# A change to a kernel

A Trainium2 kernel in raw Bass. Each change is traced through the code before it is run; then its result is given, and at the end why.

## The inputs

From the reference program:

~~~python
kernel_name = 'mk_decoder_preln_d1_seqx_r8_ec0aa5'
~~~

The reference program's inputs, by name, type and shape:

~~~text
x: float32 [2, 256, 256]
ctx_2048: float32 [2, 512, 256]
mask_BxS2_bk0: bool [2, 512]
L0_attn_Wq: float32 [256, 256]
L0_attn_bq: float32 [256]
L0_attn_Wk: float32 [256, 256]
L0_attn_bk: float32 [256]
L0_attn_Wv: float32 [256, 256]
L0_attn_bv: float32 [256]
L0_attn_Wo: float32 [256, 256]
L0_attn_bo: float32 [256]
L0_ffn_router_weight: float32 [16, 256]
L0_ffn_router_bias: float32 [16]
L0_ffn_gate_up_proj: float32 [16, 256, 512]
L0_ffn_gate_up_proj_bias: float32 [16, 512]
L0_ffn_down_proj: float32 [16, 256, 256]
L0_ffn_down_proj_bias: float32 [16, 256]
~~~

## The kernel

This version passes the check below. Parts that the changes do not touch are left out, as marked.

~~~python
import math
from contextlib import ExitStack
import concourse.bass as bass
from concourse import mybir
F32 = mybir.dt.float32
F32R = mybir.dt.float32r
BF16 = mybir.dt.bfloat16
U8 = mybir.dt.uint8
ALU = mybir.AluOpType
ACT = mybir.ActivationFunctionType
AX = mybir.AxisListType
P = 128
B, S, D = 2, 256, 256
M = 512
H, DH = 16, 16
E, F = 16, 256
TOP_K = 4
T = B * S
NC = T // P
QC = S // P
KD = D // P
KM = M // P
HG = 4
NG = H // HG
G8 = P // DH
BLK = 3
HP = 32
EPS = 1e-5
ALPHA, LIMIT = 1.702, 7.0
GLU_MAX = LIMIT / (1.0 + math.exp(-ALPHA * LIMIT))
NEG = -1e30
GU = 2 * F * KD
DW = D * KD
def decoder_layer(nc, x_d, ctx_d, ctxT_d, wqkv_d, wo_d, params_d, rows_d, mask_d, dbias_d, we_d, out_d):
    ctx = ExitStack()
    with ctx:
        def sb(name, shape, dt=F32):
            return ctx.enter_context(nc.sbuf_tensor(name, shape, dt))
        def sem(name):
            return ctx.enter_context(nc.semaphore(name))
        PS = ctx.enter_context(nc.psum_tensor("PS", [P, 8, 512], F32))
        x = sb("x", [P, NC, D])
        ctx_sb = sb("ctx_sb", [P, B * KM, D])
        ctxT = sb("ctxT", [P, B * KD, M])
        wqkv = sb("wqkv", [P, 3, KD, D])
        wo = sb("wo", [P, KD, D])
        params = sb("params", [P, 4 + 4 * E + KD * E])
        rows = sb("rows", [P, 2 * D + E])
        mask8 = sb("mask8", [1, B * M], U8)
        dbias = sb("dbias", [E, D])
        raw_g = [sb(f"raw_g{i}", [P, GU]) for i in range(2)]
        raw_w = [sb(f"raw_w{i}", [P, DW]) for i in range(2)]
        bq, bk = params[:, 0:2], params[:, 2:4]
        gub = params[:, 4:4 + 4 * E].rearrange("p (e g m) -> p e g m", e=E, g=2)
        routerT = params[:, 4 + 4 * E:].rearrange("p (k e) -> p k e", k=KD)
        bv_b, bo_b, rb_b = rows[:, 0:D], rows[:, D:2 * D], rows[:, 2 * D:]
        ident = sb("ident", [P, P])
        ident_bf = sb("ident_bf", [P, P], BF16)
        causal = sb("causal", [P, P], BF16)
        headmask = sb("headmask", [P, G8])
        parity = sb("parity", [P, 2])
        ones_bf = sb("ones_bf", [1, P], BF16)
        warm = sb("warm", [P, 512], BF16)
        half = sb("half", [P, NC])
        ones_f = sb("ones_f", [P, E])
        one1 = sb("one1", [1, P])
        xb = sb("xb", [P, NC, D])
        xn = sb("xn", [P, NC, D])
        xT = sb("xT", [P, KD, T])
        kT = sb("kT", [P, KD, T])
        qpar = sb("qpar", [P, KD, 2, T])
        vp = sb("vp", [P, NC, H, HP])
        pr = sb("pr", [P, 2, 2, BLK * P])
        pt = sb("pt", [P, 2, HG, BLK, P])
        nmax = sb("nmax", [P, 2, 2, QC])
        osum = sb("osum", [P, NG, T])
        rsum = sb("rsum", [P, QC, H])
        att = sb("att", [P, NC, D])
        attT = sb("attT", [P, KD, T])
        x2 = sb("x2", [P, NC, D])
        x3 = sb("x3", [P, NC, D])
        stats = sb("stats", [P, NC, 6])
        mv = sb("mv", [P, NC, 2])
        ve = sb("ve", [P, NC])
        rstd = sb("rstd", [P, NC])
        maskf = sb("maskf", [1, B * M])
        pen = sb("pen", [1, B * M], BF16)
        valid1 = sb("valid1", [1, B])
        valid = sb("valid", [P, B])
        xmax = sb("xmax", [P, NC])
        xscale = sb("xscale", [P, NC])
        xbias = sb("xbias", [P, NC])
        xsum = sb("xsum", [P, NC])
        xrec = sb("xrec", [P, NC])
        xrv = sb("xrv", [P, NC])
        logits = sb("logits", [P, NC, E])
        top8 = sb("top8", [P, NC, 8])
        gt = sb("gt", [P, NC, E])
        eq = sb("eq", [P, NC, E])
        rank = sb("rank", [P, NC, E])
        need = sb("need", [P, NC])
        cnt = sb("cnt", [P, NC])
        within = sb("within", [P, NC, E])
        sel_eq = sb("sel_eq", [P, NC, E])
        sel = sb("sel", [P, NC, E])
        dlog = sb("dlog", [P, NC, E])
        elog = sb("elog", [P, NC, E])
        esel = sb("esel", [P, NC, E])
        etot = sb("etot", [P, NC])
        erec = sb("erec", [P, NC])
        score = sb("score", [P, NC, E])
        scoreT = sb("scoreT", [E, T])
        XH = sb("XH", [P, KD, T], F32R)
        XL = sb("XL", [P, KD, T], F32R)
        WHg = [sb(f"WHg{i}", [P, KD, 2, F], F32R) for i in range(2)]
        WLg = [sb(f"WLg{i}", [P, KD, 2, F], F32R) for i in range(2)]
        WHd = [sb(f"WHd{i}", [P, KD, D], F32R) for i in range(2)]
        WLd = [sb(f"WLd{i}", [P, KD, D], F32R) for i in range(2)]
        HH = [sb(f"HH{i}", [P, KD, T], F32R) for i in range(2)]
        HL = [sb(f"HL{i}", [P, KD, T], F32R) for i in range(2)]
        bup1 = sb("bup1", [P, E, 2])
        kh, kl = ([X[0][:, m, :] for m in range(KD)] for X in (HH, HL))
        qh, ql = ([X[1][:, m, :].rearrange("p (r b q) -> p r b q", r=2, b=B) for m in range(KD)] for X in (HH, HL))
        q2 = [qpar[:, m, :, :].rearrange("p r (b c q) -> p r b c q", b=B, c=QC)[:, :, :, QC - 1, :] for m in range(KD)]
        keys_flat = qpar[:, :, :, :].rearrange("p k r t -> p (k r t)")
        pt_flat = pt[:, :, :, :, :].rearrange("p s h c q -> p (s h c q)")
        xp = [keys_flat[:, i * M:(i + 1) * M] for i in range(2)]
        xpt = [keys_flat[:, (2 + i) * M:(3 + i) * M].rearrange("p (c q) -> p c q", q=P) for i in range(2)]
        glu, upc, hid = (pt_flat[:, i * KD * T:(i + 1) * KD * T].rearrange("p (m t) -> p m t", m=KD) for i in range(3))
        acc = x3
        qkv_in = [sem(f"w{n}_in") for n in "qkv"]
        x_in = [sem(f"x_in{c}") for c in range(NC)]
        param_in, row_in, ctx_in, ctxT_in, wo_in, mask_in, dbias_in = (
            sem(n) for n in ("param_in", "row_in", "ctx_in", "ctxT_in", "wo_in", "mask_in", "dbias_in"))
        raw_g_in = [sem(f"raw_g_in{i}") for i in range(2)]
        raw_w_in = [sem(f"raw_w_in{i}") for i in range(2)]
        const_step, xb_done, ident_done, warm_done = (sem(n) for n in ("const_step", "xb_done", "ident_done", "warm_done"))
        dve_step = sem("dve_step")
        bn_done, stat_done, rstd_done, xn_done = sem("bn_done"), sem("stat_done"), sem("rstd_done"), sem("xn_done")
        lnT_done = sem("lnT_done")
        xT_done = [sem(f"xT_done{b}") for b in range(B)]
        attT_done = [sem(f"attT_done{b}") for b in range(B)]
        q_ps, k_ps, v_ps = sem("q_ps"), sem("k_ps"), sem("v_ps")
        q_done, k_done, v_done = sem("q_done"), sem("k_done"), sem("v_done")
        parity_done, mask_done = sem("parity_done"), sem("mask_done")
        sc_done, max_done, exp_done, pT_done = sem("sc_done"), sem("max_done"), sem("exp_done"), sem("pT_done")
        pt_done = [sem(f"pt_done{j}") for j in range(2)]
        av_done, o_done = sem("av_done"), sem("o_done")
        back_done, att_done, proj_done = (sem(n) for n in ("back_done", "att_done", "proj_done"))
        pen_done, valid_ps, valid_done = sem("pen_done"), sem("valid_ps"), sem("valid_done")
        xs_done, xbias_done, xexp_done, xpT_done = sem("xs_done"), sem("xbias_done"), sem("xexp_done"), sem("xpT_done")
        xpt_done, xav_done, x3_done = sem("xpt_done"), sem("xav_done"), sem("x3_done")
        xh_done, xl_done = sem("xh_done"), sem("xl_done")
        kh_done, kl_done, qh_done, ql_done = (sem(n) for n in ("kh_done", "kl_done", "qh_done", "ql_done"))
        logit_ps, dlog_done, elog_done, score_done = sem("logit_ps"), sem("dlog_done"), sem("elog_done"), sem("score_done")
        scoreT_ps, scoreT_done, dbias_ps = sem("scoreT_ps"), sem("scoreT_done"), sem("dbias_ps")
        whg_done, wlg_done, whd_done, wld_done = sem("whg_done"), sem("wlg_done"), sem("whd_done"), sem("wld_done")
        gu_done, glu_done, up_done, upc_done = (sem(n) for n in ("gu_done", "glu_done", "up_done", "upc_done"))
        hid_done, hh_done, hl_done, y_done, acc_done = (
            sem(n) for n in ("hid_done", "hh_done", "hl_done", "y_done", "acc_done"))
        scaled_done, added_done = sem("scaled_done"), sem("added_done")
        out_done = sem("out_done")
        XS_BANK, XT_BANK, XV_BANK = (7, 2, 4, 5), (3, 4, 6, 3), (1, 2, 4, 5)
        NV = 2 * B * NG
        Q_BANK = (2, 7)
        TAIL = 2 * NG + 3
        block = ctx.enter_context(nc.Block())
        def wait(eng, s, value):
            if not isinstance(value, int) or value > 0:
                eng.wait_ge(s, value)
        LAST = E - 1
        LAST_BANK = (6, 6, 7, 0)
        PARTS = [(b, m) for b in range(B) for m in range(KD)]
        def all_experts(eng, body, last):
            for e in (0, 1):
                body(e, e, 0)
            with eng.Fori(1, E // 2 - 1) as pair:
                for slot in (0, 1):
                    body(pair * 2 + slot, slot, pair)
            body(LAST - 1, 0, LAST // 2)
            last()
# ... lines 182 to 184 left out
        def _(sp):
# ... lines 186 to 194 left out
            sp.dma_start(ctx_sb[:, :, :], ctx_d.rearrange("b (c p) d -> p (b c) d", p=P)).then_inc(ctx_in, 16)
            with sp.Fori(1, E // 2) as pair:
                for slot in (0, 1):
                    sp.wait_ge(wlg_done, pair * 2 + slot - 1)
                    expert = we_d[bass.ts(pair * 2 + slot, 1)].rearrange("e p n -> p (e n)")
                    sp.dma_start(raw_g[slot][:, :], expert[:, 0:GU]).then_inc(raw_g_in[slot], 16)
                    sp.wait_ge(wld_done, pair * 2 + slot - 1)
                    sp.dma_start(raw_w[slot][:, :], expert[:, GU:]).then_inc(raw_w_in[slot], 16)
            for c in range(NC):
# ... lines 204 to 207 left out
        def _(pool):
            step = [0]
            def link(ins):
                step[0] += 1
                ins.then_inc(const_step, 1)
                pool.wait_ge(const_step, step[0])
# ... lines 214 to 225 left out
            link(g.affine_select(out=headmask[:, :], in_=headmask[:, :], compare_op=ALU.is_ge, fill=0.0, base=0,
                                 pattern=[[-DH, G8]], channel_multiplier=1))
            g.affine_select(out=headmask[:, :], in_=headmask[:, :], compare_op=ALU.is_ge, fill=0.0, base=DH - 1,
                            pattern=[[DH, G8]], channel_multiplier=-1).then_inc(mask_done, 1)
            g.memset(ones_bf[:, :], 1.0)
            g.memset(ones_f[:, :], 1.0)
            g.memset(one1[:, :], 1.0)
            g.memset(vp[:, :, :, DH:HP], 1.0)
            def rstds(n):
                chunks = slice(0, NC) if n == 0 else slice((n - 1) % B * QC, (n - 1) % B * QC + QC)
                pool.wait_ge(stat_done, n + 1)
                g.tensor_tensor(rstd[:, chunks], ve[:, chunks], half[:, chunks], ALU.pow).then_inc(rstd_done, 1)
            rstds(0)
            pool.wait_ge(row_in, 16)
            for c in range(NC):
                pool.wait_ge(x_in[c], 16)
                i = g.tensor_tensor(xb[:, c, :], x[:, c, :], bo_b, ALU.add)
            i.then_inc(xb_done, 1)
            def low_gate_up(e, slot):
                wait(pool, whg_done, e + 1)
                wait(pool, gu_done, (e - 1) * 4)
                g.tensor_tensor(WLg[slot][:, :, :, :].rearrange("p k g f -> p (k g f)"), raw_g[slot][:, :],
                                WHg[slot][:, :, :, :].rearrange("p k g f -> p (k g f)").bitcast(F32), ALU.subtract
                                ).then_inc(wlg_done, 1)
            def low_down(e, slot):
                wait(pool, whd_done, e + 1)
                wait(pool, y_done, (e - 1) * 2)
                g.tensor_tensor(WLd[slot][:, :, :].rearrange("p k d -> p (k d)"), raw_w[slot][:, :],
                                WHd[slot][:, :, :].rearrange("p k d -> p (k d)").bitcast(F32), ALU.subtract
                                ).then_inc(wld_done, 1)
            def low_keys(m):
                pool.wait_ge(kh_done, m + 1)
                g.tensor_tensor(kl[m], kT[:, m, :], kh[m].bitcast(F32), ALU.subtract).then_inc(kl_done, 1)
            low_keys(0)
            low_keys(1)
            low_gate_up(0, 0)
            low_down(0, 0)
            low_gate_up(1, 1)
            for n in range(1, 5):
                rstds(n)
            def expert(e, slot, pair):
                if not isinstance(e, int) or e + 2 < E:
                    low_gate_up(e + 2, slot)
                if not isinstance(e, int) or e + 1 < E:
                    low_down(e + 1, 1 - slot)
            def last():
                for c in range(NC):
                    pool.wait_ge(scaled_done, c + 1)
                    pool.wait_ge(acc_done, (LAST - 1) * NC + c + 1)
                    g.tensor_tensor(acc[:, c, :], acc[:, c, :], xn[:, c, :], ALU.add).then_inc(added_done, 1)
            all_experts(pool, expert, last)
        @block.scalar
        def _(act):
            a = nc.scalar
            for c in (1, 3):
                act.dma_start(x[:, c, :], xv[:, c, :]).then_inc(x_in[c], 16)
            act.dma_start(rows[:, :], rows_d.rearrange("(a n) -> a n", a=1).to_broadcast([P, 2 * D + E])).then_inc(row_in, 16)
            act.dma_start(params[:, :], params_d).then_inc(param_in, 16)
            act.dma_start(mask8[:, :], mask_d.rearrange("(a n) -> a n", a=1)).then_inc(mask_in, 16)
            act.dma_start(dbias[:, :], dbias_d).then_inc(dbias_in, 16)
            a.preload_act_table_set("natural_log_exp_and_others")
            act.wait_ge(lnT_done, 1)
            a.activation(xT[:, :, 0:S], PS[:, 0, :].rearrange("p (k n) -> p k n", k=KD), ACT.Copy).then_inc(xT_done[0], 1)
            def high_gate_up(e, slot, pair):
                act.wait_ge(raw_g_in[slot], pair * 16 + 16)
                wait(act, gu_done, (e - 1) * 4)
                a.activation(WHg[slot][:, :, :, :].rearrange("p k g f -> p (k g f)"), raw_g[slot][:, :], ACT.Copy
                             ).then_inc(whg_done, 1)
            def high_down(e, slot, pair):
                act.wait_ge(raw_w_in[slot], pair * 16 + 16)
                wait(act, y_done, (e - 1) * 2)
                a.activation(WHd[slot][:, :, :].rearrange("p k d -> p (k d)"), raw_w[slot][:, :], ACT.Copy
                             ).then_inc(whd_done, 1)
            def high_keys(m):
                act.wait_ge(k_done, m + 1)
                a.activation(kh[m], kT[:, m, :], ACT.Copy).then_inc(kh_done, 1)
            def high_queries(m):
                act.wait_ge(q_done, m + 1)
                for r in range(2):
                    i = a.activation(qh[m][:, r], q2[m][:, r], ACT.Copy)
                i.then_inc(qh_done, 1)
            high_keys(0)
            high_queries(0)
            high_keys(1)
            def exps(v):
                for j in range(2):
                    act.wait_ge(max_done, 2 * v + j + 1)
                    if v >= 2:
                        act.wait_ge(pT_done, 2 * v + j - 3)
                    for qc, cols in ((0, slice(0, P)), (1, slice(P, BLK * P))):
                        i = a.activation(pr[:, v % 2, j, cols], PS[:, 2 * (v % 3) + j, cols], ACT.Exp,
                                         bias=nmax[:, v % 2, j, qc:qc + 1])
                    i.then_inc(exp_done, 1)
            def context_exp(c):
                act.wait_ge(xbias_done, c + 1)
                if c >= 2:
                    act.wait_ge(xpT_done, c - 1)
                a.activation(xp[c % 2], PS[:, XS_BANK[c], :], ACT.Exp, bias=xbias[:, c:c + 1], scale=xscale[:, c:c + 1],
                             accum_out=xsum[:, c:c + 1]).then_inc(xexp_done, 1)
            def context_take(c):
                act.wait_ge(xpT_done, c + 1)
                if c >= 2:
                    act.wait_ge(xav_done, c - 1)
                a.activation(xpt[c % 2].rearrange("p h q -> p (h q)"), PS[:, XT_BANK[c], :], ACT.Copy
                             ).then_inc(xpt_done, 1)
            for v in range(NV + 2):
                if v == 2:
                    high_queries(1)
                if v < NV:
                    exps(v)
                if v == 3:
                    high_gate_up(0, 0, 0)
                if 1 <= v <= NV:
                    w = v - 1
                    act.wait_ge(pT_done, 2 * w + 2)
                    if w >= 4:
                        act.wait_ge(av_done, w // 2 - 1)
                    a.activation(pt[:, w // 2 % 2, 2 * (w % 2) + 1, :, :].rearrange("p c q -> p (c q)"),
                                 PS[:, 2 * (w % 3) + 1, 0:BLK * P], ACT.Copy).then_inc(pt_done[1], 1)
                if v >= 3 and v % 2 == 1:
                    u = (v - 3) // 2
                    b, hg = divmod(u, NG)
                    act.wait_ge(av_done, u + 1)
                    a.activation(osum[:, hg, b * S:(b + 1) * S], PS[:, 6, 0:S], ACT.Copy).then_inc(o_done, 1)
                if v == NV:
                    context_exp(0)
                if v == 4:
                    high_down(0, 0, 0)
                if v == 5:
                    high_gate_up(1, 1, 0)
            context_take(0)
            context_exp(1)
            def take_turned(dst, b, bank, n, done):
                act.wait_ge(lnT_done, n)
                a.activation(dst[:, :, b * S:(b + 1) * S], PS[:, bank, :].rearrange("p (k n) -> p k n", k=KD), ACT.Copy
                             ).then_inc(done, 1)
            def take_chunk(dst, c, bank, n, done):
                act.wait_ge(lnT_done, n)
                a.activation(dst[:, :, c * P:(c + 1) * P], PS[:, bank, 0:KD * P].rearrange("p (k n) -> p k n", k=KD), ACT.Copy
                             ).then_inc(done, 1)
            def high_x(b, count, tokens):
                act.wait_ge(xT_done[b], count)
                a.activation(XH[:, :, tokens], xT[:, :, tokens], ACT.Copy).then_inc(xh_done, 1)
            take_chunk(attT, 2, 7, 5, attT_done[1])
            context_take(1)
            take_chunk(attT, 3, 3, 6, attT_done[1])
            take_chunk(xT, 2, 7, 7, xT_done[1])
            take_chunk(xT, 3, 3, 8, xT_done[1])
            context_exp(2)
            take_turned(xT, 0, 0, 9, xT_done[0])
            context_exp(3)
            context_take(2)
            high_x(0, 3, slice(0, S))
            context_take(3)
            take_chunk(xT, 2, 6, 10, xT_done[1])
            high_x(1, 4, slice(S, S + P))
            take_chunk(xT, 3, 4, 11, xT_done[1])
            high_x(1, 5, slice(S + P, T))
            act.wait_ge(dlog_done, 1)
            a.activation(elog[:, :, :], dlog[:, :, :], ACT.Exp).then_inc(elog_done, 1)
            def expert(e, slot, pair):
                def take(m):
                    act.wait_ge(gu_done, e * 4 + (2 * m + 1))
                    wait(act, hid_done, e * 2 + (m - 1))
                    a.activation(glu[:, m, :], PS[:, 2 * m, :], ACT.Gelu_apprx_sigmoid, bias=gub[:, bass.ds(e, 1), 0, m]
                                 ).then_inc(glu_done, 1)
                    act.wait_ge(gu_done, e * 4 + (2 * m + 2))
                    a.activation(upc[:, m, :], PS[:, 2 * m + 1, :], ACT.Identity, bias=bup1[:, bass.ds(e, 1), m]
                                 ).then_inc(up_done, 1)
                def high(m):
                    act.wait_ge(hid_done, e * 2 + (m + 1))
                    wait(act, y_done, (e - 1) * 2)
                    a.activation(HH[slot][:, m, :], hid[:, m, :], ACT.Copy).then_inc(hh_done, 1)
                take(0)
                take(1)
                high(0)
                if not isinstance(e, int) or e + 2 < E:
                    high_gate_up(e + 2, slot, pair + 1)
                high(1)
                if not isinstance(e, int) or e + 1 < E:
                    high_down(e + 1, 1 - slot, pair + slot)
            def scale_outputs(b):
                act.wait_ge(y_done, (LAST - 1) * 2 + b + 1)
                for c in range(b * QC, (b + 1) * QC):
                    a.activation(xn[:, c, :], PS[:, 4 + c // 2, (c % 2) * D:(c % 2 + 1) * D], ACT.Copy,
                                 scale=score[:, c, LAST - 1:LAST]).then_inc(scaled_done, 1)
            def last():
                def take(b, m):
                    half_ = slice(b * S, (b + 1) * S)
                    act.wait_ge(gu_done, LAST * 4 + 2 * m + 1)
                    act.wait_ge(hid_done, LAST * KD)
                    a.activation(glu[:, m, half_], PS[:, 2 * m, half_], ACT.Gelu_apprx_sigmoid, bias=gub[:, LAST, 0, m:m + 1]
                                 ).then_inc(glu_done, 1)
                    act.wait_ge(gu_done, LAST * 4 + 2 * m + 2)
                    a.activation(upc[:, m, half_], PS[:, 2 * m + 1, half_], ACT.Identity, bias=bup1[:, LAST, m:m + 1]
                                 ).then_inc(up_done, 1)
                def high(b, m):
                    half_ = slice(b * S, (b + 1) * S)
                    act.wait_ge(hid_done, LAST * KD + b * KD + m + 1)
                    act.wait_ge(y_done, (LAST - 1) * 2)
                    a.activation(HH[1][:, m, half_], hid[:, m, half_], ACT.Copy).then_inc(hh_done, 1)
# ... lines 427 to 438 left out
        def _(dve):
            v_ = nc.vector
            step = [0]
            def link(ins):
                step[0] += 1
                ins.then_inc(dve_step, 1)
                dve.wait_ge(dve_step, step[0])
            def row_stats(src, c):
                v_.bn_stats(stats[:, c, :], src[:, c, :]).then_inc(bn_done, 1)
            def variances(n, chunks):
                dve.wait_ge(bn_done, NC if n == 0 else NC + n * QC)
                for c in chunks:
                    i = v_.bn_aggr(mv[:, c, :], stats[:, c, :])
                link(i)
                cs = slice(chunks[0], chunks[-1] + 1)
                v_.tensor_scalar(ve[:, cs], mv[:, cs, 1], EPS, None, ALU.add).then_inc(stat_done, 1)
            def normalise(src, n, chunks):
                dve.wait_ge(rstd_done, n + 1)
                for c in chunks:
                    v_.tensor_scalar(xn[:, c, :], src[:, c, :], mv[:, c, 0:1], rstd[:, c:c + 1], ALU.subtract, ALU.mult
                                     ).then_inc(xn_done, 1)
            for c in range(NC):
                dve.wait_ge(x_in[c], 16)
                row_stats(x, c)
            variances(0, range(NC))
            normalise(x, 0, range(NC))
            dve.wait_ge(lnT_done, 2)
            v_.tensor_copy(xT[:, :, S:T], PS[:, 1, :].rearrange("p (k n) -> p k n", k=KD)).then_inc(xT_done[1], 1)
            def take_keys(m):
                dve.wait_ge(k_ps, m + 1)
                v_.tensor_scalar(kT[:, m, :], PS[:, 4 + m, :], bk[:, m:m + 1], DH ** -0.25, ALU.add, ALU.mult
                                 ).then_inc(k_done, 1)
            def take_queries(m):
                dve.wait_ge(q_ps, m + 1)
                for r in range(2):
                    i = v_.tensor_scalar(qpar[:, m, r, :], PS[:, Q_BANK[m], :], bq[:, m:m + 1], parity[:, r:r + 1], ALU.add, ALU.mult)
                i.then_inc(q_done, 1)
            def low_queries(m):
                dve.wait_ge(qh_done, m + 1)
                v_.tensor_tensor(ql[m], q2[m], qh[m].bitcast(F32), ALU.subtract).then_inc(ql_done, 1)
            dve.wait_ge(mask_done, 1)
            v_.tensor_reduce(parity[:, :], headmask[:, :].rearrange("p (i r) -> p r i", r=2), AX.X, ALU.add).then_inc(parity_done, 1)
            dve.wait_ge(parity_done, 1)
            dve.wait_ge(param_in, 16)
            v_.tensor_scalar(bup1[:, :, :], gub[:, :, 1, :], 1.0, None, ALU.add)
            dve.wait_ge(mask_in, 16)
            link(v_.tensor_copy(maskf[:, :], mask8[:, :]))
            take_keys(0)
            take_queries(0)
            low_queries(0)
            take_keys(1)
            dve.wait_ge(row_in, 16)
            def take_values(b):
                for c in range(b * QC, (b + 1) * QC):
                    dve.wait_ge(v_ps, c // 2 * 2 + 2)
                    v_.tensor_tensor(vp[:, c, :, 0:DH], PS[:, 6 + c // 2, (c % 2) * D:(c % 2 + 1) * D].rearrange("p (h d) -> p h d", d=DH),
                                     bv_b.rearrange("p (h d) -> p h d", d=DH), ALU.add).then_inc(v_done, 1)
            take_values(0)
            def outputs(b, qc, bank):
                dve.wait_ge(back_done, b * QC + qc + 1)
                heads = PS[:, bank, :].rearrange("p (h i) -> p h i", i=HP)
                link(v_.reciprocal(rsum[:, qc, :], heads[:, :, DH]))
                v_.tensor_tensor(att[:, b * QC + qc, :].rearrange("p (h i) -> p h i", i=DH), heads[:, :, 0:DH],
                                 rsum[:, qc, :].unsqueeze(2).to_broadcast([P, H, DH]), ALU.mult).then_inc(att_done, 1)
            def residual(b, j, place):
                dve.wait_ge(proj_done, b * QC + j + 1)
                link(v_.tensor_tensor(x2[:, b * QC + j, :], place, xb[:, b * QC + j, :], ALU.add))
                row_stats(x2, b * QC + j)
            def centre(b):
                cs = slice(b * QC, (b + 1) * QC)
                dve.wait_ge(bn_done, NC + (b + 1) * QC)
                for c in range(b * QC, (b + 1) * QC):
                    i = v_.bn_aggr(mv[:, c, :], stats[:, c, :])
                link(i)
                v_.tensor_scalar(ve[:, cs], mv[:, cs, 1], EPS, None, ALU.add).then_inc(stat_done, 1)
                for c in range(b * QC, (b + 1) * QC):
                    v_.tensor_scalar(xn[:, c, :], x2[:, c, :], mv[:, c, 0:1], None, ALU.subtract).then_inc(xn_done, 1)
            def context_scale(b):
                cs = slice(b * QC, (b + 1) * QC)
                dve.wait_ge(rstd_done, b + 2)
                link(v_.tensor_scalar(xscale[:, cs], rstd[:, cs], D ** -0.5, None, ALU.mult))
            def context_max(c):
                dve.wait_ge(xs_done, c + 1)
                link(v_.tensor_reduce(xmax[:, c:c + 1], PS[:, XS_BANK[c], :], AX.X, ALU.max))
                v_.tensor_scalar(xbias[:, c:c + 1], xmax[:, c:c + 1], -1.0, xscale[:, c:c + 1], ALU.mult, ALU.mult
                                 ).then_inc(xbias_done, 1)
            def context_weight(c):
                dve.wait_ge(xexp_done, c + 1)
                link(v_.reciprocal(xrec[:, c:c + 1], xsum[:, c:c + 1]))
                link(v_.tensor_tensor(xrv[:, c:c + 1], xrec[:, c:c + 1], valid[:, c // QC:c // QC + 1], ALU.mult))
            def context_out(c):
                dve.wait_ge(xav_done, c + 1)
                v_.scalar_tensor_tensor(out=x3[:, c, :], in0=PS[:, XV_BANK[c], 0:D], scalar=xrv[:, c:c + 1],
                                        in1=x2[:, c, :], op0=ALU.mult, op1=ALU.add).then_inc(x3_done, 1)
            def context_stats(c):
                dve.wait_ge(x3_done, c + 1)
                row_stats(x3, c)
            for v in range(NV + 2):
                if v < NV:
                    for j in range(2):
                        dve.wait_ge(sc_done, 2 * v + j + 1)
                        if v >= 2:
                            dve.wait_ge(exp_done, 2 * v + j - 3)
                        for qc, cols in ((0, slice(0, P)), (1, slice(P, BLK * P))):
                            i = v_.tensor_reduce(nmax[:, v % 2, j, qc:qc + 1], PS[:, 2 * (v % 3) + j, cols], AX.X, ALU.max, negate=True)
                        i.then_inc(max_done, 1)
                if v == NV:
                    dve.wait_ge(lnT_done, 4)
                    v_.tensor_copy(xT[:, :, 0:S], PS[:, 7, :].rearrange("p (k n) -> p k n", k=KD)).then_inc(xT_done[0], 1)
                if v == 1:
                    take_queries(1)
                if v == 2:
                    low_queries(1)
                if v == 3:
                    take_values(1)
                if v == 5:
                    v_.tensor_scalar(pen[:, :], maskf[:, :], -1.0, -NEG, ALU.add, ALU.mult).then_inc(pen_done, 1)
                    v_.tensor_reduce(valid1[:, :], maskf[:, :].rearrange("p (b m) -> p b m", b=B), AX.X, ALU.max).then_inc(pen_done, 1)
                if v == TAIL + 4:
                    context_scale(0)
                if 1 <= v <= NV:
                    w = v - 1
                    dve.wait_ge(pT_done, 2 * w + 1)
                    if w >= 4:
                        dve.wait_ge(av_done, w // 2 - 1)
                    v_.tensor_copy(pt[:, w // 2 % 2, 2 * (w % 2), :, :].rearrange("p c q -> p (c q)"),
                                   PS[:, 2 * (w % 3), 0:BLK * P]).then_inc(pt_done[0], 1)
                if v == TAIL - 3:
                    dve.wait_ge(valid_ps, 1)
                    v_.tensor_copy(valid[:, :], PS[:, 7, 0:B]).then_inc(valid_done, 1)
                if v in (TAIL - 1, TAIL):
                    outputs(0, v - TAIL + 1, 7)
                if v == TAIL + 1:
                    dve.wait_ge(lnT_done, 3)
                    v_.tensor_copy(attT[:, :, 0:S], PS[:, 7, :].rearrange("p (k n) -> p k n", k=KD)).then_inc(attT_done[0], 1)
                if v == TAIL + 2:
                    dve.wait_ge(xb_done, 1)
                    dve.wait_ge(proj_done, QC)
                    residual(0, 0, PS[:, 7, 0:D])
                if v == TAIL + 3:
                    residual(0, 1, PS[:, 7, D:2 * D])
                    centre(0)
                if v >= NV:
                    context_max(v - NV)
            for qc in range(QC):
                outputs(1, qc, (5, 0)[qc])
            dve.wait_ge(valid_done, 1)
            context_weight(0)
            context_weight(1)
            context_out(0)
            for j in range(QC):
                residual(1, j, PS[:, (6, 5)[j], 0:D])
            centre(1)
            context_scale(1)
            context_out(1)
            context_stats(0)
            context_stats(1)
            variances(3, (0, 1))
            normalise(x3, 3, (0, 1))
            context_max(2)
            context_max(3)
            context_weight(2)
            context_weight(3)
            def low_x(n, tokens):
                dve.wait_ge(xh_done, n)
                v_.tensor_tensor(XL[:, :, tokens], xT[:, :, tokens], XH[:, :, tokens].bitcast(F32), ALU.subtract).then_inc(xl_done, 1)
            low_x(1, slice(0, S))
            context_out(2)
            context_stats(2)
            context_out(3)
            context_stats(3)
            variances(4, (2, 3))
            normalise(x3, 4, (2, 3))
            low_x(2, slice(S, S + P))
            low_x(3, slice(S + P, T))
            dve.wait_ge(logit_ps, 3)
            link(v_.tensor_tensor(logits[:, :, :], PS[:, 7, 0:NC * E].rearrange("p (c e) -> p c e", e=E),
                                  rb_b.unsqueeze(1).to_broadcast([P, NC, E]), ALU.add))
            for c in range(NC):
                i = v_.max(top8[:, c, :], logits[:, c, :])
            link(i)
            kth = top8[:, :, TOP_K - 1:TOP_K].to_broadcast([P, NC, E])
            v_.tensor_tensor(dlog[:, :, :], logits[:, :, :], top8[:, :, 0:1].to_broadcast([P, NC, E]), ALU.subtract
                             ).then_inc(dlog_done, 1)
            v_.tensor_tensor(gt[:, :, :], logits[:, :, :], kth, ALU.is_gt)
            link(v_.tensor_tensor(eq[:, :, :], logits[:, :, :], kth, ALU.is_equal))
            link(v_.tensor_reduce(cnt[:, :], gt[:, :, :], AX.X, ALU.add))
            v_.tensor_scalar(need[:, :], cnt[:, :], -1.0, float(TOP_K), ALU.mult, ALU.add)
            for c in range(NC):
                i = v_.tensor_tensor_scan(rank[:, c, :], ones_f[:, :], eq[:, c, :], 0.0, ALU.mult, ALU.add)
            link(i)
# ... lines 630 to 633 left out
            link(v_.tensor_tensor(esel[:, :, :], elog[:, :, :], sel[:, :, :], ALU.mult))
            link(v_.tensor_reduce(etot[:, :], esel[:, :, :], AX.X, ALU.add))
            link(v_.reciprocal(erec[:, :], etot[:, :]))
            v_.tensor_tensor(score[:, :, :], esel[:, :, :], erec[:, :].unsqueeze(2).to_broadcast([P, NC, E]), ALU.mult
                             ).then_inc(score_done, 1)
            def weighted_sum(e, slot, chunks):
                for c in chunks:
                    if c % 2 == 0:
                        dve.wait_ge(y_done, e * 2 + (c // 2 + 1))
                    dve.wait_ge(acc_done, e * NC + (c + 1))
                    v_.scalar_tensor_tensor(out=acc[:, c, :], in0=PS[:, 4 + 2 * slot + c // 2, (c % 2) * D:(c % 2 + 1) * D],
                                            scalar=score[:, c, bass.ds(e, 1)], in1=acc[:, c, :], op0=ALU.mult, op1=ALU.add
                                            ).then_inc(acc_done, 1)
            def expert(e, slot, pair):
                def product(m):
                    dve.wait_ge(up_done, e * 2 + (m + 1))
                    v_.tensor_scalar(upc[:, m, :], upc[:, m, :], 1.0 - LIMIT, 1.0 + LIMIT, ALU.max, ALU.min).then_inc(upc_done, 1)
                    dve.wait_ge(glu_done, e * 2 + (m + 1))
                    dve.wait_ge(upc_done, e * 2 + (m + 1))
                    wait(dve, hl_done, e * 2 + (m - 1))
                    v_.scalar_tensor_tensor(out=hid[:, m, :], in0=glu[:, m, :], scalar=GLU_MAX, in1=upc[:, m, :],
                                            op0=ALU.min, op1=ALU.mult).then_inc(hid_done, 1)
                def low(m):
                    dve.wait_ge(hh_done, e * 2 + (m + 1))
                    v_.tensor_tensor(HL[slot][:, m, :], hid[:, m, :], HH[slot][:, m, :].bitcast(F32), ALU.subtract
                                     ).then_inc(hl_done, 1)
                product(0)
                if isinstance(e, int) and e == 0:
                    dve.wait_ge(scoreT_ps, 1)
                    v_.tensor_copy(scoreT[:, :], PS[0:E, 5, :]).then_inc(scoreT_done, 1)
                low(0)
                product(1)
                if isinstance(e, int) and e == 0:
                    low(1)
                    for c in range(NC):
# ... lines 669 to 676 left out
            def last():
                first = LAST * KD + 1
                def product(b, m):
                    half_, n = slice(b * S, (b + 1) * S), b * KD + m
                    dve.wait_ge(up_done, first + n)
                    v_.tensor_scalar(upc[:, m, half_], upc[:, m, half_], 1.0 - LIMIT, 1.0 + LIMIT, ALU.max, ALU.min
                                     ).then_inc(upc_done, 1)
                    dve.wait_ge(glu_done, first + n)
                    dve.wait_ge(upc_done, first + n)
                    dve.wait_ge(hl_done, LAST * KD)
                    v_.scalar_tensor_tensor(out=hid[:, m, half_], in0=glu[:, m, half_], scalar=GLU_MAX, in1=upc[:, m, half_],
                                            op0=ALU.min, op1=ALU.mult).then_inc(hid_done, 1)
                def low(b, m):
                    half_ = slice(b * S, (b + 1) * S)
                    dve.wait_ge(hh_done, first + b * KD + m)
                    v_.tensor_tensor(HL[1][:, m, half_], hid[:, m, half_], HH[1][:, m, half_].bitcast(F32), ALU.subtract
                                     ).then_inc(hl_done, 1)
# ... lines 694 to 702 left out
                for c in range(NC):
                    dve.wait_ge(y_done, LAST * 2 + max(c, 1))
                    dve.wait_ge(added_done, c + 1)
                    v_.scalar_tensor_tensor(out=acc[:, c, :], in0=PS[:, LAST_BANK[c], (c % 2) * D:(c % 2 + 1) * D],
# ... lines 707 to 710 left out
        def _(pe):
            t = nc.tensor
            def transposes(src, b, bank, ready, count):
                for j in range(QC):
                    pe.wait_ge(ready, count - QC + j + 1)
                    for k in range(KD):
                        i = t.transpose(PS[:, bank, (k * 2 + j) * P:(k * 2 + j + 1) * P],
                                        src[:, b * QC + j, k * P:(k + 1) * P], ident[:, :])
                i.then_inc(lnT_done, 1)
            def turn_chunk(src, c, bank):
                for k in range(KD):
                    i = t.transpose(PS[:, bank, k * P:(k + 1) * P], src[:, c, k * P:(k + 1) * P], ident[:, :])
                i.then_inc(lnT_done, 1)
            pe.wait_ge(warm_done, 1)
            def keep_warm(bank, n):
                for _ in range(n):
                    t.matmul(PS[:, bank, :], warm[:, 0:P], warm[:, :], start=True, stop=True)
            keep_warm(7, 14)
            pe.wait_ge(ident_done, 1)
            for b in range(B):
                transposes(xn, b, b, xn_done, (b + 1) * QC)
            def project_heads(j, m, bank, done):
                for b in range(B):
                    pe.wait_ge(xT_done[b], 1)
                    for k in range(KD):
                        i = t.matmul(PS[:, bank, b * S:(b + 1) * S], wqkv[:, j, k, m * P:(m + 1) * P], xT[:, k, b * S:(b + 1) * S],
                                     start=(k == 0), stop=(k == KD - 1))
                i.then_inc(done, 1)
# ... lines 739 to 743 left out
            def project_values(b):
                for c in range(b * QC, (b + 1) * QC):
                    for k in range(KD):
                        i = t.matmul(PS[:, 6 + c // 2, (c % 2) * D:(c % 2 + 1) * D], xT[:, k, c * P:(c + 1) * P], wqkv[:, 2, k, :],
                                     start=(k == 0), stop=(k == KD - 1))
                    i.then_inc(v_ps, 1)
            pe.wait_ge(qkv_in[2], 16)
            project_values(0)
            def scores(v):
                u, pair = divmod(v, 2)
                b, hg = divmod(u, NG)
                g, r = divmod(hg, 2)
# ... lines 756 to 763 left out
                for j in range(2):
                    diagonal = PS[:, 2 * (v % 3) + j, :].rearrange("p (a k) -> p a k", a=2)[:, :, 0:P]
                    t.matmul(diagonal, ident_bf[:, :], causal[:, :].unsqueeze(1).to_broadcast([P, 2, P]), start=True, stop=False,
                             skip_group_check=True)
                outs = [PS[:, 2 * (v % 3) + j, :] for j in range(2)]
                tiles = [slice(HP * (2 * pair + j), HP * (2 * pair + j + 1)) for j in range(2)]
                for out, tile in zip(outs, tiles):
                    t.matmul(out[:, 0:P], qpar[tile, g, r, b * S:b * S + P], kT[tile, g, b * S:b * S + P],
                             start=False, stop=True, skip_group_check=True)
                for n, (q, k) in enumerate(((qh, kh), (ql, kh), (qh, kl))):
                    for out, tile in zip(outs, tiles):
                        i = t.matmul(out[:, P:BLK * P], q[g][tile, r, b, :], k[g][tile, b * S:(b + 1) * S],
                                     start=False, stop=True, skip_group_check=True)
                        if n == 2:
                            i.then_inc(sc_done, 1)
            def turn(v):
                for j in range(2):
                    pe.wait_ge(exp_done, 2 * v + j + 1)
                    for n in range(BLK):
                        i = t.transpose(PS[:, 2 * (v % 3) + j, n * P:(n + 1) * P], pr[:, v % 2, j, n * P:(n + 1) * P], ident[:, :])
                    i.then_inc(pT_done, 1)
            def values(u):
                b, hg = divmod(u, NG)
# ... lines 787 to 790 left out
                if u >= 1:
                    pe.wait_ge(o_done, u)
                for n, (qc, kc) in enumerate(((0, 0), (1, 0), (1, 1))):
                    for h in range(HG):
                        i = t.matmul(PS[HP * h:HP * (h + 1), 6, qc * P:(qc + 1) * P], vp[:, b * QC + kc, hg * HG + h, :],
                                     pt[:, u % 2, h, n, :], start=(kc == 0), stop=(kc == qc))
                i.then_inc(av_done, 1)
            def turn_back(b, qc, bank):
                pe.wait_ge(o_done, (b + 1) * NG)
                for hg in range(NG):
                    i = t.transpose(PS[:, bank, hg * P:(hg + 1) * P], osum[:, hg, b * S + qc * P:b * S + (qc + 1) * P], ident[:, :])
                i.then_inc(back_done, 1)
            def project(b, places):
                for j in range(QC):
                    c = b * QC + j
                    pe.wait_ge(attT_done[b], 1 if b == 0 else j + 1)
                    for k in range(KD):
                        i = t.matmul(places[j], attT[:, k, c * P:(c + 1) * P], wo[:, k, :],
                                     start=(k == 0), stop=(k == KD - 1))
                    i.then_inc(proj_done, 1)
            def context_scores(c):
                b = c // QC
                pe.wait_ge(xT_done[b], 2 if b == 0 else c - QC + 2)
                for k in range(KD):
                    t.matmul(PS[:, XS_BANK[c], :], xT[:, k, c * P:(c + 1) * P], ctxT[:, b * KD + k, :], start=(k == 0), stop=False)
                t.matmul(PS[:, XS_BANK[c], :], ones_bf[:, :], pen[:, b * M:(b + 1) * M], start=False, stop=True
                         ).then_inc(xs_done, 1)
            def context_turn(c):
                pe.wait_ge(xexp_done, c + 1)
                for j in range(KM):
                    i = t.transpose(PS[:, XT_BANK[c], j * P:(j + 1) * P], xp[c % 2][:, j * P:(j + 1) * P], ident[:, :])
                i.then_inc(xpT_done, 1)
            def context_values(c):
                pe.wait_ge(xpt_done, c + 1)
                for j in range(KM):
                    i = t.matmul(PS[:, XV_BANK[c], 0:D], xpt[c % 2][:, j, :], ctx_sb[:, (c // QC) * KM + j, :],
                                 start=(j == 0), stop=(j == KM - 1))
                i.then_inc(xav_done, 1)
            def logits_of(b, count, chunks):
                pe.wait_ge(xT_done[b], count)
                for c in chunks:
                    for k in range(KD):
                        i = t.matmul(PS[:, 7, c * E:(c + 1) * E], xT[:, k, c * P:(c + 1) * P], routerT[:, k, :],
                                     start=(k == 0), stop=(k == KD - 1))
                i.then_inc(logit_ps, 1)
            for v in range(NV + 2):
# ... lines 837 to 845 left out
                if 1 <= v <= NV:
                    turn(v - 1)
                if v >= 3 and v % 2 == 1:
                    values((v - 3) // 2)
                if v == TAIL - 3:
                    pe.wait_ge(pen_done, 2)
                    pe.wait_ge(v_done, NC)
                    t.matmul(PS[:, 7, 0:B], one1[:, :], valid1[:, :], start=True, stop=True).then_inc(valid_ps, 1)
                if v == TAIL - 1:
                    pe.wait_ge(valid_done, 1)
# ... lines 856 to 869 left out
            context_turn(0)
            for qc in range(QC):
                turn_back(1, qc, (5, 0)[qc])
            pe.wait_ge(ctx_in, 16)
            context_values(0)
# ... lines 875 to 916 left out
            def turn_scores():
                pe.wait_ge(score_done, 1)
                for c in range(NC):
                    i = t.transpose(PS[0:E, 5, c * P:(c + 1) * P], score[:, c, :], ident[:, :])
                i.then_inc(scoreT_ps, 1)
            def gate_up(e, slot):
                pe.wait_ge(wlg_done, e + 1)
                for m in range(2):
                    for part in range(2):
# ... lines 926 to 932 left out
                        i.then_inc(gu_done, 1)
                    if m == 0 and isinstance(e, int) and e == 1:
                        turn_scores()
            def down(e, slot):
# ... lines 937 to 948 left out
            def weighted_biases():
                pe.wait_ge(scoreT_done, 1)
                pe.wait_ge(dbias_in, 16)
                for c in range(NC):
                    t.matmul(PS[:, 6 + c // 2, (c % 2) * D:(c % 2 + 1) * D], scoreT[:, c * P:(c + 1) * P], dbias[:, :], start=True, stop=True
                             ).then_inc(dbias_ps, 1)
            def both(e, slot, pair):
                if not isinstance(e, int) or e + 1 < E:
                    gate_up(e + 1, 1 - slot)
                if isinstance(e, int) and e == 0:
                    weighted_biases()
                down(e, slot)
# ... lines 961 to 979 left out
def kernel(**inputs):
# ... lines 981 to 984 left out
    def rows_in(w):
        return w.reshape(-1, P, w.shape[-1]).transpose(1, 0, 2)
# ... lines 987 to 1004 left out
    args = [nc.dram_tensor(n, v.shape, mybir.dt.from_np(v.dtype), kind="ExternalInput").ap() for n, v in arrays.items()]
    out = nc.dram_tensor("out_d", (B, S, D), F32, kind="ExternalOutput").ap()
# ... lines 1007 to 1010 left out
~~~

## The check

Each version is built for the chip and then run in the instruction-level simulator with its race detector on. The run must end, and the outputs must be finite and agree with the reference within bounds. A version can fail by a data race, a semaphore race, a deadlock, NaN or inf, wrong values, a read of memory that it has not written, or a refusal by the build. The simulator fills memory that was never written with NaN and refuses most reads of bytes that still belong to an earlier tile. The race detector takes semaphore waits and drains, with what follows from them, as order. Queue order serves between TensorE's matmuls and transposes, except in the row-tile case below; on another engine it does not order a compute instruction's write after an earlier compute instruction's read, whatever the distance. It also counts as data races, when nothing orders them, two engines on one PSUM bank and 32-partition quadrant, reads included; two matmuls from different row tiles of one tiling mode into one bank and quadrant; and two Pool instructions in which different Q7 cores both read or both write the same 16 partitions, the cores being counted from each operand's start partition. A wait on an engine's compute instruction covers its earlier compute instructions. Most reads of SBUF or PSUM bytes last written under another tensor's name are refused, padding included.

## Change 1, to the kernel above

~~~diff
--- before.py
+++ after.py
@@ -72,7 +72,7 @@
         vp = sb("vp", [P, NC, H, HP])
         pr = sb("pr", [P, 2, 2, BLK * P])
         pt = sb("pt", [P, 2, HG, BLK, P])
-        nmax = sb("nmax", [P, 2, 2, QC])
+        nmax = sb("nmax", [P, 2, QC, 2])
         osum = sb("osum", [P, NG, T])
         rsum = sb("rsum", [P, QC, H])
         att = sb("att", [P, NC, D])
@@ -308,14 +308,15 @@
             high_queries(0)
             high_keys(1)
             def exps(v):
-                for j in range(2):
-                    act.wait_ge(max_done, 2 * v + j + 1)
-                    if v >= 2:
-                        act.wait_ge(pT_done, 2 * v + j - 3)
-                    for qc, cols in ((0, slice(0, P)), (1, slice(P, BLK * P))):
+                for qc, cols in ((0, slice(0, P)), (1, slice(P, BLK * P))):
+                    act.wait_ge(max_done, 2 * v + qc + 1)
+                    for j in range(2):
+                        if v >= 2 and qc == 0:
+                            act.wait_ge(pT_done, 2 * v + j - 3)
                         i = a.activation(pr[:, v % 2, j, cols], PS[:, 2 * (v % 3) + j, cols], ACT.Exp,
-                                         bias=nmax[:, v % 2, j, qc:qc + 1])
-                    i.then_inc(exp_done, 1)
+                                         bias=nmax[:, v % 2, qc, j:j + 1])
+                        if qc == 1:
+                            i.then_inc(exp_done, 1)
             def context_exp(c):
                 act.wait_ge(xbias_done, c + 1)
                 if c >= 2:
@@ -535,13 +536,12 @@
                 row_stats(x3, c)
             for v in range(NV + 2):
                 if v < NV:
-                    for j in range(2):
-                        dve.wait_ge(sc_done, 2 * v + j + 1)
-                        if v >= 2:
-                            dve.wait_ge(exp_done, 2 * v + j - 3)
-                        for qc, cols in ((0, slice(0, P)), (1, slice(P, BLK * P))):
-                            i = v_.tensor_reduce(nmax[:, v % 2, j, qc:qc + 1], PS[:, 2 * (v % 3) + j, cols], AX.X, ALU.max, negate=True)
-                        i.then_inc(max_done, 1)
+                    dve.wait_ge(sc_done, 2 * v + 2)
+                    if v >= 2:
+                        dve.wait_ge(exp_done, 2 * v - 2)
+                    pair = slice(2 * (v % 3), 2 * (v % 3) + 2)
+                    for qc, cols in ((0, slice(0, P)), (1, slice(P, BLK * P))):
+                        v_.tensor_reduce(nmax[:, v % 2, qc, :], PS[:, pair, cols], AX.X, ALU.max, negate=True).then_inc(max_done, 1)
                 if v == NV:
                     dve.wait_ge(lnT_done, 4)
                     v_.tensor_copy(xT[:, :, 0:S], PS[:, 7, :].rearrange("p (k n) -> p k n", k=KD)).then_inc(xT_done[0], 1)
~~~

### Trace

1. The hunks, in the diff's order.
   - Declaration of `nmax`: `[P, 2, 2, QC]` becomes `[P, 2, QC, 2]`. The axes are now v parity, `qc`, `j`; QC = S // P = 2, so the size is the same.
   - ScalarE `exps(v)`: `qc` is the outer loop and `j` the inner. It touches `max_done`, `pT_done`, `exp_done`, `pr`, `nmax`, and PSUM banks 2*(v % 3) and 2*(v % 3)+1.
   - VectorE loop over v: four reductions become two. Each covers both banks through `PS[:, pair, cols]`, with one wait on `sc_done`, one on `exp_done` and one increment of `max_done` per reduction.

2. Shape and layout of `nmax`. The writer is `nmax[:, v % 2, qc, :]`, a `[P, 2]` output over j. The reader is `nmax[:, v % 2, qc, j:j + 1]`, a `[P, 1]` bias. For v = 0, qc = 1, j = 0, the writer puts the negated maximum of bank 0, columns 128:384, at element (0, 1, 0), and the reader takes (0, 1, 0). The indices agree, and no other printed line names `nmax`.

3. Is the new reduction legal? `PS[:, pair, cols]` is `[P, 2, 128]` for qc = 0 and `[P, 2, 256]` for qc = 1, in fp32. The partition is dim 0, and the later steps are 512 elements across banks and 1 within a bank. `AX.X` folds the innermost axis and leaves `[P, 2]`. It has one PSUM input and an SBUF output on VectorE. The Trainium skill's page "Advanced Engine Details and Errata" states that trn2 may read several PSUM banks with one instruction. Bank pairs are 0:2, 2:4 and 4:6 for v % 3 = 0, 1, 2, all inside the 8 banks. `pair` is a local name in the VectorE body; `expert` there has its own parameter of that name. Legal.

4. Counts on `sc_done` and `exp_done` at VectorE. `scores(v)` increments `sc_done` twice, at n == 2 for each j, so 2v + 2 means that both banks are written. For v = 0 the wait is 2, for v = 3 it is 8, and for v = 7 (NV = 2*2*4 = 16, a middle trip) it is 16; for v = 15 it is 32. `exp_done` receives two increments per v, so after `exps(v-2)` it stands at 2(v-1) = 2v - 2. At v = 2 the wait is 2, which is all of `exps(0)`. The overwrite of `nmax[:, 0]` at v = 2 therefore follows all four exponentials of v = 0, because a wait on an engine's compute instruction covers its earlier compute instructions. That reuse is ordered.

5. Counts on `pT_done` at ScalarE. For v = 2, qc = 0: j = 0 waits for 1, j = 1 waits for 2. `turn(0)` gives 1 after reading `pr[:, 0, 0]` and 2 after `pr[:, 0, 1]`. The qc = 1 pass has no wait of its own, but it comes after both waits on the same queue. Writes to `pr` are covered.

6. Does `turn(v)` still see finished data? `exp_done` is incremented only at qc == 1, first for j = 0 and then for j = 1. `turn(v)` waits for 2v + j + 1. At v = 0, j = 0 it waits for 1, which is the exponential of bank 0 columns 128:384, and the earlier column 0:128 exponential is covered by it. TensorE then overwrites bank 0 while ScalarE may be reading bank 1, a different bank. VectorE's second reduction, which reads both banks, was required by `max_done` 2v + 2 before any qc = 1 exponential, so TensorE's write is behind it. Ordered.

7. Can the new waits deadlock? `max_done` totals two per v, as before. VectorE's first reduction of v needs both score increments, and the printed score matmuls of one call run without a wait between j = 0 and j = 1. The waits at the head of `scores` are left out and are not guessed at. ScalarE's qc = 1 pass needs `max_done` 2v + 2, which VectorE issues straight after 2v + 1 with no wait in between. No cycle appears in the printed lines.

8. PSUM banks between VectorE and ScalarE: is the earlier release of `max_done` safe? The writer side is now
   `v_.tensor_reduce(nmax[:, v % 2, qc, :], PS[:, pair, cols], ...).then_inc(max_done, 1)`
   once for qc = 0 and once for qc = 1. The reader side is `act.wait_ge(max_done, 2 * v + qc + 1)`, followed by an activation that reads `PS[:, 2 * (v % 3) + j, cols]`.
   At v = 0, the qc = 0 reduction reads banks 0 and 1, columns 0:128, and brings `max_done` to 1. VectorE goes on to the qc = 1 reduction, which reads banks 0 and 1, columns 128:384. ScalarE's wait for qc = 0 is `max_done` >= 1, now met, so it reads bank 0 columns 0:128 and then bank 1 columns 0:128, on all 128 partitions.
   The bytes differ, but the banks and all four quadrants are the same.

9. Does anything else order those two reads? From the VectorE side, the second reduction has no wait at all between it and the first. From the ScalarE side, at v = 0 there is no `pT_done` wait, and the first wait for the second reduction is `max_done` >= 2, placed after both qc = 0 activations. At v = 2 the waits are `max_done` >= 5 and `pT_done` >= 1 and 2; the latter concern `turn(0)` and say nothing about the second reduction of v = 2, which reads banks 4 and 5. At v = 15 the wait is `max_done` >= 31 while the reduction that gives 32 reads banks 0 and 1. The pattern is the same on all sixteen trips.
   In the earlier code, `i.then_inc(max_done, 1)` stood after both column ranges of bank j, so ScalarE entered bank j only when VectorE had left it.

10. Is a pair of reads harmful? The Trainium skill's page "PSUM — Partial Sum Buffer" says that ScalarE and VectorE reads on one bank and quadrant collide even at disjoint columns, and that access must be guarded by bank and quadrant rather than by address. The check counts exactly this as a data race, reads included. The suspicion stands: the qc = 0 activations and the qc = 1 reduction share a bank with no order.

11. Remaining places, briefly. `pt` copies by VectorE and ScalarE wait on `pT_done` as before and touch banks behind `turn`. `context_max` and `context_exp` use `XS_BANK` and are unchanged. `max_done` is incremented by one engine only, so no wait on it can be met by rival increments. Values are those of the earlier code where order holds, since each maximum is taken over the same columns.

12. Weighing. Shapes, counts, reuse of `nmax` and `pr`, and liveness all close. The one fault is the unordered access to banks 2*(v % 3) and 2*(v % 3)+1 between VectorE's second reduction and ScalarE's first two exponentials. It is present from v = 0, before any other doubtful point, and does not depend on an unseen line. The forecast is a data race of the PSUM bank kind.

Verdict before the run: it fails with a data race (chance of passing: 4 in 100).

### Result

The version failed with a data race.

~~~text
PsumBankConflict: PSUM bank conflict (core 0): Activation READ(PS) and the earlier DVE READ(PS) both use PSUM bank 0, partitions 0-31, and nothing orders them: the earlier instruction is DVE instruction #26 and engine Activation is only synchronized with DVE instructions through #25.
Prior Instruction I-768 : DVE TensorReduce out=[dt.float32@nmax_set+2:[[8, 128], [1, 2]]] in=[dt.float32@PS_set+128:[[4096, 128], [512, 2], [1, 256]]] op=AluOpType.max axis=AxisListType.X negate=True  update:S[max_done]++1
Current Instruction I-247 : ACT Activation wait:S[max_done]>=1 out=[dt.float32@pr_set:[[1536, 128], [1, 128]]] in=[dt.float32@PS_set:[[4096, 128], [1, 128]], dt.float32@nmax_set:[[8, 128], [1, 1]], 1, 0] func=ActivationFunctionType.Exp 
~~~

## Trying a fix

Steps 8 to 10 found it. Prior I-768 (DVE #26, offset 128, counts 2 and 256) is the qc = 1 reduction at v = 0; current I-247 is the first exponential, its `max_done` wait of 1 reaching only #25. Both passes must wait for 2 * v + 2.

~~~diff
--- before.py
+++ after.py
@@ -310,5 +310,5 @@
             def exps(v):
                 for qc, cols in ((0, slice(0, P)), (1, slice(P, BLK * P))):
-                    act.wait_ge(max_done, 2 * v + qc + 1)
+                    act.wait_ge(max_done, 2 * v + 2)
                     for j in range(2):
                         if v >= 2 and qc == 0:
~~~

Every exponential of v now follows both reductions of v, so VectorE has left both banks. The count is reachable: VectorE issues its two reductions with no wait between them, and its `exp_done` wait of 2v - 2 concerns v - 2 only. Layout and the two-bank reductions stay. What remains open is a second fault hidden behind v = 0, or one in the left-out waits of `scores`; neither looks likely. Chance of passing: 93 in 100.

The patched version passed the check.

The run confirms that the later count orders both exponential passes behind both reductions and that no second fault appears in the check; the patched version was not run on a chip. The patch cures the fault. It gives up the overlap of the qc = 0 exponentials with the second reduction, which the shared banks forbid. The wait on the qc = 1 pass repeats a count already met, so one wait before the loop would do.

## Why change 1 failed

The deciding rule is in the stated check and in the Trainium skill's PSUM page: different engines must be kept apart by bank and 32-partition quadrant, reads included. Before the change, `i.then_inc(max_done, 1)` followed both ranges of one bank.

On a chip the results can be wrong if the reads overlap: that page reports measured collisions of ScalarE and VectorE reads, with wrong data and status 1004.

The trace in hindsight. Steps 8 to 10 decided it, and the message bears them out. Step 7's liveness view rested partly on the left-out head of `scores`; the patched version, which keeps the two reductions and asks for a later `max_done`, settles that doubt for the simulator. It also settles the `nmax` layout and the two-bank reduction there. The trace named no second fault, and the run of the patched version showed none.

To carry over. When an engine's accesses to PSUM are regrouped across banks or columns, check that every access by another engine to the same bank and 32-partition quadrant is ordered against each of them, reads included, and not merely against the one that produced its data.
